# Raw-Bass fused kernel for a gated selective-scan block followed by a top-2 mixture of experts, pipelined across batches on five engines

A Trainium2 kernel in raw Bass, reviewed for correctness before it was run.

## The reference

~~~python
import numpy as np
import jax
import jax.numpy as jnp
def _softmax(x, axis=-1):
    return jax.nn.softmax(x, axis=axis)
def _gelu(x):
    return jax.nn.gelu(x, approximate=True)
def _silu(x):
    return jax.nn.silu(x)
def _sigmoid(x):
    return jax.nn.sigmoid(x)
def _layernorm(x, axis=-1, eps=1e-05):
    m = jnp.mean(x, axis=axis, keepdims=True)
    v = jnp.var(x, axis=axis, keepdims=True)
    return (x - m) / jnp.sqrt(v + eps)
def _scatter_add(tgt, idx, src, axis=0):
    return tgt.at[idx].add(src)
def _segment_sum(src, seg, n):
    return jax.ops.segment_sum(src, seg, n)
kernel_name = 'mk_flamingo_gated_d1_seqx_r8_465a3d'
def setup_inputs(seed: int=0):
    np.random.seed(seed)
    _w = jnp.asarray
    def _rec_inputs():
        import jax
        import jax.numpy as jnp
        _rk = jax.random.key(seed)
        x = 4.136e-05 + 0.9999 * jax.random.normal(jax.random.fold_in(_rk, 1), (4, 256, 256), jnp.float32)
        _lenS = 256 - jax.random.randint(jax.random.fold_in(_rk, 7), (4,), 0, max(1, 256 // 4) + 1, jnp.int32)
        _lenS2 = 256 - jax.random.randint(jax.random.fold_in(_rk, 8), (4,), 0, max(1, 256 // 4) + 1, jnp.int32)
        _ctx_1024P = jax.random.normal(jax.random.fold_in(_rk, 11), (4, 16, 128), jnp.float32)
        _ctx_1024c = jax.random.dirichlet(jax.random.fold_in(_rk, 511), 0.3 * jnp.ones((16,), jnp.float32), (4, 256))
        _ctx_1024t = jnp.einsum('bsk,bkd->bsd', _ctx_1024c, _ctx_1024P)
        _ctx_1024t = _ctx_1024t * jax.lax.rsqrt(jnp.mean(jnp.square(_ctx_1024t)) + 1e-12) * 0.953939
        ctx_1024 = -0.000292821 + 1.00034 * (_ctx_1024t + 0.3 * jax.random.normal(jax.random.fold_in(_rk, 611), (4, 256, 128), jnp.float32))
        _g = jax.random.normal(jax.random.fold_in(_rk, 9001), (2, 1), jnp.float32)
        _g = jnp.sign(_g) * jnp.maximum(jnp.abs(_g), 1.0) + (_g == 0) * 1.0
        g_xattn = _g[0]
        g_ffn = _g[1]
        return (x, ctx_1024, g_xattn, g_ffn)
    x, ctx_1024, g_xattn, g_ffn = _rec_inputs()
    def _L0_xattn_setup():
        import jax, jax.numpy as jnp
        import numpy as np
        import math
        B, L, DM = (2, 256, 128)
        DS, DC, EXP = (16, 4, 2)
        DI = EXP * DM
        DR = math.ceil(DM / 16)
        DT_MIN, DT_MAX, DT_FLOOR = (0.001, 0.1, 0.0001)
        def _ssm_forward(hidden_states, z, in_proj_w, conv_w, conv_b, x_proj_w, dt_proj_w, dt_proj_b, A_log, D):
            b = hidden_states.shape[0]
            x = jnp.einsum('ed,bld->bel', in_proj_w, hidden_states)
            xp = jnp.pad(x, ((0, 0), (0, 0), (DC - 1, 0)))
            xc = jax.lax.conv_general_dilated(xp, conv_w[:, None, :], window_strides=(1,), padding='VALID', dimension_numbers=('NCH', 'OIH', 'NCH'), feature_group_count=DI)
            u = jax.nn.silu(xc + conv_b[None, :, None])
            x_dbl = jnp.einsum('ke,bel->bkl', x_proj_w, u)
            dt_lo = x_dbl[:, :DR]
            Bm = x_dbl[:, DR:DR + DS]
            Cm = x_dbl[:, DR + DS:]
            delta = jax.nn.softplus(jnp.einsum('er,brl->bel', dt_proj_w, dt_lo) + dt_proj_b[None, :, None])
            A = -jnp.exp(A_log)
            def step(state, xs):
                d_t, B_t, C_t, u_t = xs
                dA = jnp.exp(d_t[..., None] * A)
                state = state * dA + (d_t * u_t)[..., None] * B_t[:, None, :]
                y_t = jnp.einsum('ben,bn->be', state, C_t)
                return (state, y_t)
            xs = (jnp.moveaxis(delta, -1, 0), jnp.moveaxis(Bm, -1, 0), jnp.moveaxis(Cm, -1, 0), jnp.moveaxis(u, -1, 0))
            state0 = jnp.zeros((b, DI, DS), delta.dtype)
            _, ys = jax.lax.scan(step, state0, xs)
            y = jnp.moveaxis(ys, 0, -1)
            y = y + D[None, :, None] * u
            y = y * jax.nn.silu(z)
            return jnp.swapaxes(y, 1, 2)
        key = jax.random.key(seed)
        ks = jax.random.split(key, 8)
        hidden_states = jax.random.normal(ks[0], (B, L, DM), jnp.float32)
        z = jax.random.normal(ks[1], (B, DI, L), jnp.float32)
        in_proj_w = jax.random.normal(ks[2], (DI, DM), jnp.float32) * DM ** (-0.5)
        conv_w = jax.random.normal(ks[3], (DI, DC), jnp.float32) * DC ** (-0.5)
        conv_b = jnp.zeros((DI,), jnp.float32)
        x_proj_w = jax.random.normal(ks[4], (DR + 2 * DS, DI), jnp.float32) * DI ** (-0.5)
        dt_std = DR ** (-0.5)
        dt_proj_w = jax.random.uniform(ks[5], (DI, DR), jnp.float32, -dt_std, dt_std)
        dt = jnp.exp(jax.random.uniform(ks[6], (DI,), jnp.float32) * (math.log(DT_MAX) - math.log(DT_MIN)) + math.log(DT_MIN))
        dt = jnp.clip(dt, DT_FLOOR)
        dt_proj_b = dt + jnp.log(-jnp.expm1(-dt))
        A_log = jnp.log(jnp.broadcast_to(jnp.arange(1, DS + 1, dtype=jnp.float32), (DI, DS)))
        D = jnp.ones((DI,), jnp.float32)
        return dict(hidden_states=hidden_states, z=z, in_proj_w=in_proj_w, conv_w=conv_w, conv_b=conv_b, x_proj_w=x_proj_w, dt_proj_w=dt_proj_w, dt_proj_b=dt_proj_b, A_log=A_log, D=D)
    _L0_xattn_all = _L0_xattn_setup()
    _L0_xattn_in = {k: v for k, v in _L0_xattn_all.items() if k in ('in_proj_w', 'conv_w', 'conv_b', 'x_proj_w', 'dt_proj_w', 'dt_proj_b', 'A_log', 'D')}
    del _L0_xattn_all
    def _L0_ffn_setup():
        import jax, jax.numpy as jnp
        import numpy as np
        NUM_EXPERTS = 8
        EXPERTS_PER_TOK = 2
        key = jax.random.key(seed)
        k1, k2, k3, k4, k5 = jax.random.split(key, 5)
        B, T, D, F, E = (4, 128, 256, 128, NUM_EXPERTS)
        return {'x': jax.random.normal(k1, (B, T, D), dtype=jnp.float32), 'router_w': jax.random.normal(k2, (D, E), dtype=jnp.float32) * 0.02, 'gate_proj': jax.random.normal(k3, (E, D, F), dtype=jnp.float32) * 0.02, 'up_proj': jax.random.normal(k4, (E, D, F), dtype=jnp.float32) * 0.02, 'down_proj': jax.random.normal(k5, (E, F, D), dtype=jnp.float32) * 0.02}
    _L0_ffn_all = _L0_ffn_setup()
    _L0_ffn_in = {k: v for k, v in _L0_ffn_all.items() if k in ('router_w', 'gate_proj', 'up_proj', 'down_proj')}
    del _L0_ffn_all
    return {'x': x, 'ctx_1024': ctx_1024, 'g_xattn': g_xattn, 'g_ffn': g_ffn, 'L0_xattn_in_proj_w': _L0_xattn_in['in_proj_w'], 'L0_xattn_conv_w': _L0_xattn_in['conv_w'], 'L0_xattn_conv_b': _L0_xattn_in['conv_b'], 'L0_xattn_x_proj_w': _L0_xattn_in['x_proj_w'], 'L0_xattn_dt_proj_w': _L0_xattn_in['dt_proj_w'], 'L0_xattn_dt_proj_b': _L0_xattn_in['dt_proj_b'], 'L0_xattn_A_log': _L0_xattn_in['A_log'], 'L0_xattn_D': _L0_xattn_in['D'], 'L0_ffn_router_w': _L0_ffn_in['router_w'], 'L0_ffn_gate_proj': _L0_ffn_in['gate_proj'], 'L0_ffn_up_proj': _L0_ffn_in['up_proj'], 'L0_ffn_down_proj': _L0_ffn_in['down_proj']}
def reference(x, ctx_1024, g_xattn, g_ffn, L0_xattn_in_proj_w, L0_xattn_conv_w, L0_xattn_conv_b, L0_xattn_x_proj_w, L0_xattn_dt_proj_w, L0_xattn_dt_proj_b, L0_xattn_A_log, L0_xattn_D, L0_ffn_router_w, L0_ffn_gate_proj, L0_ffn_up_proj, L0_ffn_down_proj):
    import jax
    import jax.numpy as jnp
    def _L0_xattn_ref(hidden_states, z, in_proj_w, conv_w, conv_b, x_proj_w, dt_proj_w, dt_proj_b, A_log, D):
        import jax, jax.numpy as jnp
        import numpy as np
        import math
        B, L, DM = (2, 256, 128)
        DS, DC, EXP = (16, 4, 2)
        DI = EXP * DM
        DR = math.ceil(DM / 16)
        DT_MIN, DT_MAX, DT_FLOOR = (0.001, 0.1, 0.0001)
        def _ssm_forward(hidden_states, z, in_proj_w, conv_w, conv_b, x_proj_w, dt_proj_w, dt_proj_b, A_log, D):
            b = hidden_states.shape[0]
            x = jnp.einsum('ed,bld->bel', in_proj_w, hidden_states)
            xp = jnp.pad(x, ((0, 0), (0, 0), (DC - 1, 0)))
            xc = jax.lax.conv_general_dilated(xp, conv_w[:, None, :], window_strides=(1,), padding='VALID', dimension_numbers=('NCH', 'OIH', 'NCH'), feature_group_count=DI)
            u = jax.nn.silu(xc + conv_b[None, :, None])
            x_dbl = jnp.einsum('ke,bel->bkl', x_proj_w, u)
            dt_lo = x_dbl[:, :DR]
            Bm = x_dbl[:, DR:DR + DS]
            Cm = x_dbl[:, DR + DS:]
            delta = jax.nn.softplus(jnp.einsum('er,brl->bel', dt_proj_w, dt_lo) + dt_proj_b[None, :, None])
            A = -jnp.exp(A_log)
            def step(state, xs):
                d_t, B_t, C_t, u_t = xs
                dA = jnp.exp(d_t[..., None] * A)
                state = state * dA + (d_t * u_t)[..., None] * B_t[:, None, :]
                y_t = jnp.einsum('ben,bn->be', state, C_t)
                return (state, y_t)
            xs = (jnp.moveaxis(delta, -1, 0), jnp.moveaxis(Bm, -1, 0), jnp.moveaxis(Cm, -1, 0), jnp.moveaxis(u, -1, 0))
            state0 = jnp.zeros((b, DI, DS), delta.dtype)
            _, ys = jax.lax.scan(step, state0, xs)
            y = jnp.moveaxis(ys, 0, -1)
            y = y + D[None, :, None] * u
            y = y * jax.nn.silu(z)
            return jnp.swapaxes(y, 1, 2)
        return _ssm_forward(hidden_states, z, in_proj_w, conv_w, conv_b, x_proj_w, dt_proj_w, dt_proj_b, A_log, D)
    def _L0_ffn_ref(x, router_w, gate_proj, up_proj, down_proj):
        import jax, jax.numpy as jnp
        import numpy as np
        NUM_EXPERTS = 8
        EXPERTS_PER_TOK = 2
        E, K = (NUM_EXPERTS, EXPERTS_PER_TOK)
        scores = jnp.einsum('btd,de->bte', x, router_w).astype(jnp.float32)
        routing_weights, routing_idx = jax.lax.top_k(jax.nn.softmax(scores, axis=-1), K)
        routing_weights = (routing_weights / jnp.sum(routing_weights, axis=-1, keepdims=True)).astype(x.dtype)
        onehot = jax.nn.one_hot(routing_idx, E, dtype=x.dtype)
        dispatch_mask = jnp.sum(onehot, axis=2)
        combine_weights = jnp.einsum('btke,btk->bte', onehot, routing_weights)
        dispatched = x[:, :, None, :] * dispatch_mask[..., None]
        gate = jnp.einsum('bted,edf->btef', dispatched, gate_proj)
        up = jnp.einsum('bted,edf->btef', dispatched, up_proj)
        act = jax.nn.silu(gate) * up
        expert_out = jnp.einsum('btef,efd->bted', act, down_proj)
        return jnp.einsum('bted,bte->btd', expert_out, combine_weights)
    x = x + jnp.tanh(g_xattn[0]) * _L0_xattn_ref(ctx_1024, _layernorm(x, axis=-1), L0_xattn_in_proj_w, L0_xattn_conv_w, L0_xattn_conv_b, L0_xattn_x_proj_w, L0_xattn_dt_proj_w, L0_xattn_dt_proj_b, L0_xattn_A_log, L0_xattn_D)
    x = x + jnp.tanh(g_ffn[0]) * _L0_ffn_ref(_layernorm(x, axis=-1), L0_ffn_router_w, L0_ffn_gate_proj, L0_ffn_up_proj, L0_ffn_down_proj)
    return x
_drawn_inputs = setup_inputs
def setup_inputs(seed=0):
    import zlib
    import numpy as np
    out = dict(_drawn_inputs(seed))
    spreads = {'L0_xattn_conv_b': (0.0, 0.1), 'L0_xattn_D': (1.0, 0.2)}
    factors = {'L0_xattn_dt_proj_w': 7.952,
     'L0_xattn_dt_proj_b': 3.297,
     'L0_xattn_A_log': 2.894,
     'L0_ffn_router_w': 8.0,
     'L0_ffn_gate_proj': 7.416,
     'L0_ffn_up_proj': 7.331,
     'L0_ffn_down_proj': 7.387}
    for name, (base, spread) in spreads.items():
        noise = np.random.default_rng([zlib.crc32(name.encode()), seed]).standard_normal(out[name].shape)
        drawn = base * np.exp(spread * noise) if base else spread * noise
        out[name] = jnp.asarray(drawn.astype(out[name].dtype))
    for name, factor in factors.items():
        out[name] = (out[name] * factor).astype(out[name].dtype)
    return out
~~~

## The kernel

A first version; none has passed the check yet.

The kernel folds the depthwise convolution into the input projection, runs the 16-state scan on VectorE with decays from ScalarE and inputs from GpSimd, and transposes each state through TensorE so that C can be applied per token. While batch b is scanned, batch b+1 is projected and the expert layer of batch b-1 runs in the gaps of the same 16-step loop. Every hand-off is a counting semaphore with a fixed number of uses per batch. B is broadcast over partitions by a matmul on a three-way bf16 split, which keeps close to fp32 accuracy.

~~~python
import concourse.bass as bass
from concourse import mybir
from contextlib import ExitStack
def mamba_moe_program(nc, x, ctx_t, w_in_t, conv_w_t, cols, w_x, w_dt_t, w_router, w_gate, w_up, w_down,
                      gains, consts, out):
    fp32 = mybir.dt.float32
    bf16 = mybir.dt.bfloat16
    u32 = mybir.dt.uint32
    ALU = mybir.AluOpType
    ACT = mybir.ActivationFunctionType
    P = 128
    B, L, DI = x.shape
    EC = DI // P
    TC = L // P
    DM = ctx_t.shape[0]
    TAPS = conv_w_t.shape[0] // DI
    NS = 16
    NE = w_router.shape[2]
    NP = NE // 2
    F = w_down.shape[0]
    DR = w_dt_t.shape[0]
    DT0 = 96
    XW = DT0 + DR
    PAD = TAPS - 1
    EPS = 1e-5
    assert EC == 2 and TC == 2 and DM == P and F == P and EC * L == 512
    T_USES = NS + 2
    M_USES = 4 + NS // 2
    G_USES = 1 + NP
    U_USES = 1 + 2 * NP
    RING = 4
    PCHAIN = 9
    FCHAIN = 12
    FVAR = 5
    ctx = ExitStack()
    with ctx:
        def sb(name, shape, dt=fp32):
            return ctx.enter_context(nc.sbuf_tensor(name, shape, dt))
        def bank(name):
            return ctx.enter_context(nc.psum_tensor(name, [P, 512], fp32))
        def sem(name):
            return ctx.enter_context(nc.semaphore(name))
        x_sb = sb("x_sb", [P, B, TC, DI])
        ctx_sb = sb("ctx_sb", [P, B, PAD + L])
        win_sb = sb("win_sb", [P, DI])
        convw_sb = sb("convw_sb", [P, TAPS, DI])
        wk_sb = sb("wk_sb", [P, TAPS, DI])
        cols_sb = sb("cols_sb", [P, 3 * EC + EC * NS])
        convb = cols_sb[:, 0:EC]
        dtb = cols_sb[:, EC:2 * EC]
        dcol = cols_sb[:, 2 * EC:3 * EC]
        alog = cols_sb[:, 3 * EC:3 * EC + EC * NS]
        a_exp = sb("a_exp", [P, EC * NS])
        a_neg = sb("a_neg", [P, EC, NS])
        wx_sb = sb("wx_sb", [P, EC, XW + NS])
        wdt_sb = sb("wdt_sb", [P, DI])
        router_sb = sb("router_sb", [P, EC, NE])
        gate_sb = sb("gate_sb", [P, NE, EC, F])
        up_sb = sb("up_sb", [P, NE, EC, F])
        down_sb = sb("down_sb", [P, NE, DI])
        gains_sb = sb("gains_sb", [P, 2])
        tg = sb("tg", [P, 2])
        consts_sb = sb("consts_sb", [P, P + 32 + NE + 1])
        ident = consts_sb[:, 0:P]
        pick_f = consts_sb[0:DT0, P:P + 32]
        iota = consts_sb[:, P + 32:P + 32 + NE]
        minus_half = consts_sb[:, P + 32 + NE:P + 32 + NE + 1]
        pick = sb("pick", [DT0, 32], bf16)
        diag_d = sb("diag_d", [P, EC, P])
        zst = sb("zst", [P, B * TC, 6])
        zmv = sb("zmv", [P, B * TC, 2])
        zve = sb("zve", [P, B * TC])
        zrs = sb("zrs", [P, B * TC])
        znm = sb("znm", [P, B * TC])
        sz = sb("sz", [P, TC, L])
        u = sb("u", [P, EC, L])
        xs = sb("xs", [XW, L])
        part3 = sb("part3", [DT0, L], bf16)
        rest1 = sb("rest1", [DT0, L])
        mid64 = sb("mid64", [DT0, L], bf16)
        rest2 = sb("rest2", [DT0, L])
        pre = sb("pre", [P, EC, L])
        nabs = sb("nabs", [P, EC, L])
        texp = sb("texp", [P, EC, L])
        tp1 = sb("tp1", [P, EC, L])
        tln = sb("tln", [P, EC, L])
        nfix = sb("nfix", [P, EC, L])
        sp = sb("sp", [P, EC, L])
        c_next = sb("c_next", [P, TC, NS])
        b_all = sb("b_all", [P, NS, L])
        delta = sb("delta", [P, EC, L])
        du = sb("du", [P, EC, L])
        c_t = sb("c_t", [P, TC, NS])
        dbu = sb("dbu", [P, RING, EC, L])
        h = sb("h", [P, RING, EC, L])
        acc = sb("acc", [P, TC, DI])
        yg = sb("yg", [P, TC, DI])
        x1 = sb("x1", [P, TC, DI])
        fst = sb("fst", [P, TC, 6])
        fmv = sb("fmv", [P, TC, 2])
        fve = sb("fve", [P, TC])
        frs = sb("frs", [P, TC])
        xn = sb("xn", [P, TC, DI])
        xnt = sb("xnt", [P, EC, L])
        sc = sb("sc", [P, TC, NE])
        smax = sb("smax", [P, TC])
        esc = sb("esc", [P, TC, NE])
        top = sb("top", [P, TC, 8])
        topi = sb("topi", [P, TC, 8], u32)
        topf = sb("topf", [P, TC, 8])
        tsum = sb("tsum", [P, TC])
        trec = sb("trec", [P, TC])
        hot1 = sb("hot1", [P, TC, NE])
        hot2 = sb("hot2", [P, TC, NE])
        wt = sb("wt", [P, TC, NE])
        gpre = sb("gpre", [P, NP, 2 * L])
        gs = sb("gs", [P, NP, 2 * L])
        wbc = sb("wbc", [P, NP, 2 * L])
        gw = sb("gw", [P, NP, 2 * L])
        hid = sb("hid", [P, 2, 2 * L])
        out_sb = sb("out_sb", [P, TC, DI])
        da = [bank("da0"), bank("da1")]
        tb = [bank("tb0"), bank("tb1")]
        gb, ub, ob, mb = bank("gb"), bank("ub"), bank("ob"), bank("mb")
        ld_ctx, ld_in, ld_x, ld_col = sem("ld_ctx"), sem("ld_in"), sem("ld_x"), sem("ld_col")
        ld_wx, ld_ffn = sem("ld_wx"), sem("ld_ffn")
        pad_ready, wk_ready, pick_ready = sem("pad_ready"), sem("wk_ready"), sem("pick_ready")
        aexp_ready, a_ready, diag_ready, tanh_ready = sem("aexp_ready"), sem("a_ready"), sem("diag_ready"), sem("tanh_ready")
        zchain, zrs_ready, zn_ready = sem("zchain"), sem("zrs_ready"), sem("zn_ready")
        m_full, m_read = sem("m_full"), sem("m_read")
        high_ready, pchain, texp_ready, tln_ready = sem("high_ready"), sem("pchain"), sem("texp_ready"), sem("tln_ready")
        delta_ready, du_ready, c_ready = sem("delta_ready"), sem("du_ready"), sem("c_ready")
        da_ready, dbu_ready, scan_done = sem("da_ready"), sem("dbu_ready"), sem("scan_done")
        t_full, t_read, sz_ready, x1_ready = sem("t_full"), sem("t_read"), sem("sz_ready"), sem("x1_ready")
        fchain, frs_ready, xn_ready, esc_ready = sem("fchain"), sem("frs_ready"), sem("xn_ready"), sem("esc_ready")
        w_ready, g_full, g_read, u_full, u_read = sem("w_ready"), sem("g_full"), sem("g_read"), sem("u_full"), sem("u_read")
        gs_ready, gw_ready, down_done = sem("gs_ready"), sem("gw_ready"), sem("down_done")
        out_ready, out_stored = sem("out_ready"), sem("out_stored")
        block = ctx.enter_context(nc.Block())
        @block.sync
        def _(sp_):
            sp_.dma_start(win_sb[:, :], w_in_t).then_inc(ld_in, 16)
            sp_.dma_start(convw_sb[:, :, :].rearrange("p k e -> p (k e)"),
                          conv_w_t.partition_broadcast(P)).then_inc(ld_in, 16)
            sp_.dma_start(ctx_sb[:, :, PAD:PAD + L], ctx_t).then_inc(ld_ctx, 16)
            sp_.dma_start(cols_sb[:, :], cols).then_inc(ld_col, 16)
            sp_.dma_start(consts_sb[:, :], consts).then_inc(ld_col, 16)
            sp_.dma_start(gains_sb[:, :], gains.partition_broadcast(P)).then_inc(ld_col, 16)
            sp_.dma_start(wx_sb[:, :, :], w_x).then_inc(ld_wx, 16)
            sp_.dma_start(wdt_sb[DT0:DT0 + DR, :], w_dt_t).then_inc(ld_wx, 16)
            sp_.dma_start(router_sb[:, :, :], w_router).then_inc(ld_ffn, 16)
            sp_.dma_start(gate_sb[:, :, :, :], w_gate).then_inc(ld_ffn, 16)
            sp_.dma_start(up_sb[:, :, :, :], w_up).then_inc(ld_ffn, 16)
            sp_.dma_start(down_sb[:, :, :], w_down).then_inc(ld_ffn, 16)
            def store(b):
                sp_.wait_ge(out_ready, b + 1)
                sp_.dma_start(out[b].rearrange("(c p) e -> p c e", p=P), out_sb[:, :, :]).then_inc(out_stored, 16)
            store(0)
            with sp_.Fori(1, B - 1) as b:
                store(b)
            store(B - 1)
            sp_.wait_ge(out_stored, 16 * B)
        @block.gpsimd
        def _(gp):
            gp.memset(ctx_sb[:, :, 0:PAD], 0.0).then_inc(pad_ready, 1)
            gp.wait_ge(ld_col, 48)
            gp.wait_ge(zchain, 3 * B * TC)
            gp.tensor_tensor(zrs[:, :], zve[:, :], minus_half.to_broadcast([P, B * TC]), ALU.pow)\
              .then_inc(zrs_ready, 1)
            def state_input(b, n, first):
                if n == 0:
                    gp.wait_ge(du_ready, b + 1)
                if n % 2 == 0:
                    gp.wait_ge(m_read, M_USES * b + 4 + n // 2 + 1)
                if not first or n >= RING:
                    gp.wait_ge(scan_done, NS * b + n - RING + 1)
                gp.tensor_tensor(dbu[:, n % RING, :, :], du[:, :, :],
                                 b_all[:, n, :].unsqueeze(1).to_broadcast([P, EC, L]), ALU.mult)\
                  .then_inc(dbu_ready, 1)
            def inv_std(b):
                gp.wait_ge(fchain, FCHAIN * b + FVAR)
                gp.tensor_tensor(frs[:, :], fve[:, :], minus_half.to_broadcast([P, TC]), ALU.pow)\
                  .then_inc(frs_ready, 1)
            def weigh(b, j, first):
                gp.wait_ge(gs_ready, NP * b + j + 1)
                gp.wait_ge(u_read, U_USES * b + 1 + j + 1)
                if not first:
                    gp.wait_ge(u_read, U_USES * (b - 1) + 1 + NP + j + 1)
                gp.tensor_tensor(gw[:, j, :], gs[:, j, :], wbc[:, j, :], ALU.mult).then_inc(gw_ready, 1)
            def body(b, first, ffn, ffn_first):
                for n in range(NS):
                    state_input(b, n, first)
                    if ffn and n == 4:
                        inv_std(b - 1)
                    if ffn and 11 <= n < 11 + NP:
                        weigh(b - 1, n - 11, ffn_first)
            body(0, True, False, False)
            body(1, False, True, True)
            with gp.Fori(2, B) as b:
                body(b, False, True, False)
            inv_std(B - 1)
            for j in range(NP):
                weigh(B - 1, j, False)
        @block.scalar
        def _(act):
            act.dma_start(x_sb[:, :, :, :], x.rearrange("b (c p) e -> p b c e", p=P)).then_inc(ld_x, 16)
            act.wait_ge(ld_col, 48)
            act.activation(a_exp[:, :], alog, ACT.Exp).then_inc(aexp_ready, 1)
            act.activation(tg[:, :], gains_sb[:, :], ACT.Tanh).then_inc(tanh_ready, 1)
            act.activation(pick[:, :], pick_f, ACT.Copy).then_inc(pick_ready, 1)
            def conv_silu(b, first):
                act.wait_ge(m_full, M_USES * b + 1)
                if not first:
                    act.wait_ge(du_ready, b)
                    act.wait_ge(t_full, T_USES * (b - 1) + 1)
                for c in range(EC):
                    last = act.activation(u[:, c, :], mb[:, c * L:(c + 1) * L], ACT.Silu, bias=convb[:, c:c + 1])
                last.then_inc(m_read, 1)
            def x_proj_out(b):
                act.wait_ge(m_full, M_USES * b + 2)
                act.activation(xs[:, :], mb[0:XW, 0:L], ACT.Copy).then_inc(m_read, 1)
                act.wait_ge(m_read, M_USES * b + 2)
                act.activation(part3[:, :], xs[0:DT0, :], ACT.Copy).then_inc(high_ready, 1)
            def dt_out(b):
                act.wait_ge(m_full, M_USES * b + 3)
                for c in range(EC):
                    last = act.activation(pre[:, c, :], mb[:, c * L:(c + 1) * L], ACT.Identity, bias=dtb[:, c:c + 1])
                last.then_inc(m_read, 1)
            def c_out(b, first):
                act.wait_ge(m_full, M_USES * b + 4)
                if not first:
                    act.wait_ge(c_ready, b)
                act.activation(c_next[:, :, :].rearrange("p c n -> p (c n)"), mb[:, 0:TC * NS], ACT.Copy)\
                   .then_inc(m_read, 1)
            def softplus_exp(b):
                act.wait_ge(pchain, PCHAIN * b + 6)
                act.activation(texp[:, :, :], nabs[:, :, :], ACT.Exp).then_inc(texp_ready, 1)
            def softplus_ln(b):
                act.wait_ge(pchain, PCHAIN * b + 7)
                act.activation(tln[:, :, :], tp1[:, :, :], ACT.Ln).then_inc(tln_ready, 1)
            def b_out(b, j, first):
                act.wait_ge(m_full, M_USES * b + 5 + j)
                if not first:
                    act.wait_ge(dbu_ready, NS * (b - 1) + 2 * j + 2)
                act.activation(b_all[:, 2 * j:2 * j + 2, :].rearrange("p n l -> p (n l)"), mb[:, :], ACT.Copy)\
                   .then_inc(m_read, 1)
            def decay(b, n, first):
                if n == 0:
                    act.wait_ge(delta_ready, b + 1)
                if not first or n >= 2:
                    act.wait_ge(scan_done, NS * b + n - 1)
                for c in range(EC):
                    last = act.activation(da[n % 2][:, c * L + 1:(c + 1) * L], delta[:, c, 1:L], ACT.Exp,
                                          scale=a_neg[:, c, n:n + 1])
                last.then_inc(da_ready, 1)
            def skip_term(b, first):
                act.wait_ge(t_full, T_USES * b + 1)
                if not first:
                    act.wait_ge(t_read, T_USES * b)
                act.activation(acc[:, :, :].rearrange("p c e -> p (c e)"), tb[0][:, :], ACT.Copy)\
                   .then_inc(t_read, 1)
            def z_silu(b, first):
                if first:
                    act.wait_ge(zn_ready, 1)
                    act.wait_ge(ld_x, 16)
                else:
                    act.wait_ge(t_full, T_USES * b)
                for c in range(TC):
                    k = TC * b + c
                    last = act.activation(sz[:, c, :], x_of(b)[:, c, :], ACT.Silu,
                                          bias=znm_of(b)[:, c:c + 1], scale=zrs_of(b)[:, c:c + 1])
                last.then_inc(sz_ready, 1)
            def x_of(b):
                return x_sb[:, b, :, :]
            def znm_of(b):
                return znm[:, :].rearrange("p (b c) -> p b c", c=TC)[:, b, :]
            def zrs_of(b):
                return zrs[:, :].rearrange("p (b c) -> p b c", c=TC)[:, b, :]
            def xn_out(b, first):
                act.wait_ge(g_full, G_USES * b + 1)
                if not first:
                    act.wait_ge(u_full, U_USES * b)
                act.activation(xnt[:, :, :].rearrange("p c l -> p (c l)"), gb[:, :], ACT.Copy).then_inc(g_read, 1)
            def router_exp(b):
                act.wait_ge(fchain, FCHAIN * b + FVAR + 1)
                for c in range(TC):
                    last = act.activation(esc[:, c, :], sc[:, c, :], ACT.Exp, bias=smax[:, c:c + 1])
                last.then_inc(esc_ready, 1)
            def weight_out(b, j, first):
                act.wait_ge(u_full, U_USES * b + 2 + j)
                if not first:
                    act.wait_ge(gw_ready, NP * (b - 1) + j + 1)
                act.activation(wbc[:, j, :], ub[:, :], ACT.Copy).then_inc(u_read, 1)
            def gate_out(b, j):
                act.wait_ge(g_full, G_USES * b + 2 + j)
                act.activation(gpre[:, j, :], gb[:, :], ACT.Copy).then_inc(g_read, 1)
            def gate_silu(b, j, first):
                act.wait_ge(g_read, G_USES * b + 2 + j)
                if not first:
                    act.wait_ge(gw_ready, NP * (b - 1) + j + 1)
                act.activation(gs[:, j, :], gpre[:, j, :], ACT.Silu).then_inc(gs_ready, 1)
            def body(b, first, ffn, ffn_first, proj):
                for n in range(NS):
                    decay(b, n, first)
                    if n == 1:
                        skip_term(b, first)
                    if ffn and n == 3:
                        xn_out(b - 1, ffn_first)
                    if ffn and n == 4:
                        router_exp(b - 1)
                    if ffn and 4 <= n < 4 + NP:
                        gate_out(b - 1, n - 4)
                    if ffn and 7 <= n < 7 + NP:
                        weight_out(b - 1, n - 7, ffn_first)
                    if n == 7:
                        z_silu(b, first)
                        if proj:
                            conv_silu(b + 1, False)
                        if ffn:
                            for j in range(NP):
                                gate_silu(b - 1, j, ffn_first)
                    if proj and n == 9:
                        x_proj_out(b + 1)
                    if proj and n == 10:
                        dt_out(b + 1)
                        c_out(b + 1, False)
                    if proj and n == 11:
                        softplus_exp(b + 1)
                    if proj and n == 12:
                        softplus_ln(b + 1)
                        b_out(b + 1, 0, False)
                    if proj and n == 13:
                        b_out(b + 1, 1, False)
                        b_out(b + 1, 2, False)
                    if proj and n == 14:
                        b_out(b + 1, 3, False)
                        b_out(b + 1, 4, False)
                    if proj and n == 15:
                        b_out(b + 1, 5, False)
                        b_out(b + 1, 6, False)
                        b_out(b + 1, 7, False)
            conv_silu(0, True)
            x_proj_out(0)
            dt_out(0)
            c_out(0, True)
            softplus_exp(0)
            softplus_ln(0)
            for j in range(NS // 2):
                b_out(0, j, True)
            act.wait_ge(a_ready, 1)
            body(0, True, False, False, True)
            body(1, False, True, True, True)
            with act.Fori(2, B - 1) as b:
                body(b, False, True, False, True)
            body(B - 1, False, True, False, False)
            xn_out(B - 1, False)
            router_exp(B - 1)
            for j in range(NP):
                gate_out(B - 1, j)
                gate_silu(B - 1, j, False)
            for j in range(NP):
                weight_out(B - 1, j, False)
        @block.vector
        def _(dve):
            for n in range(2):
                dve.memset(da[n][:, :], 0.0).then_inc(a_ready, 1)
            dve.wait_ge(ld_in, 32)
            dve.tensor_tensor(wk_sb[:, :, :], convw_sb[:, :, :],
                              win_sb[:, :].unsqueeze(1).to_broadcast([P, TAPS, DI]), ALU.mult).then_inc(wk_ready, 1)
            dve.wait_ge(ld_x, 16)
            for k in range(B * TC):
                dve.bn_stats(zst[:, k, :], x_sb[:, k // TC, k % TC, :]).then_inc(zchain, 1)
            for k in range(B * TC):
                dve.wait_ge(zchain, B * TC)
                dve.bn_aggr(zmv[:, k, :], zst[:, k, :]).then_inc(zchain, 1)
            for k in range(B * TC):
                dve.wait_ge(zchain, 2 * B * TC)
                dve.tensor_scalar(zve[:, k:k + 1], zmv[:, k, 1:2], EPS, None, ALU.add).then_inc(zchain, 1)
            dve.wait_ge(ld_col, 48)
            for c in range(EC):
                last = dve.tensor_scalar(diag_d[:, c, :], ident, dcol[:, c:c + 1], None, ALU.mult)
            last.then_inc(diag_ready, 1)
            dve.wait_ge(aexp_ready, 1)
            dve.tensor_scalar(a_neg[:, :, :].rearrange("p c n -> p (c n)"), a_exp[:, :], -1.0, None, ALU.mult)\
               .then_inc(a_ready, 1)
            def z_shift():
                dve.wait_ge(zrs_ready, 1)
                dve.scalar_tensor_tensor(znm[:, :], zmv[:, :, 0], -1.0, zrs[:, :], ALU.mult, ALU.mult)\
                   .then_inc(zn_ready, 1)
            def split_b(b):
                k = PCHAIN * b
                dve.wait_ge(high_ready, b + 1)
                dve.tensor_tensor(rest1[:, :], xs[0:DT0, :], part3[:, :], ALU.subtract).then_inc(pchain, 1)
                dve.wait_ge(pchain, k + 1)
                dve.tensor_copy(mid64[:, :], rest1[:, :]).then_inc(pchain, 1)
                dve.wait_ge(pchain, k + 2)
                dve.tensor_tensor(rest2[:, :], rest1[:, :], mid64[:, :], ALU.subtract).then_inc(pchain, 1)
                dve.tensor_copy(part3[32:64, :], mid64[32:64, :]).then_inc(pchain, 1)
                dve.wait_ge(pchain, k + 3)
                dve.tensor_copy(part3[64:96, :], rest2[64:96, :]).then_inc(pchain, 1)
            def softplus_abs(b):
                dve.wait_ge(m_read, M_USES * b + 3)
                dve.scalar_tensor_tensor(flat(nabs), flat(pre), -1.0, flat(pre), ALU.mult, ALU.min)\
                   .then_inc(pchain, 1)
            def softplus_one(b):
                dve.wait_ge(texp_ready, b + 1)
                dve.tensor_scalar(flat(tp1), flat(texp), 1.0, None, ALU.add).then_inc(pchain, 1)
            def softplus_fix(b):
                dve.wait_ge(pchain, PCHAIN * b + 7)
                dve.scalar_tensor_tensor(flat(nfix), flat(tp1), -1.0, flat(texp), ALU.add, ALU.subtract)\
                   .then_inc(pchain, 1)
            def softplus_sum(b):
                dve.wait_ge(tln_ready, b + 1)
                dve.scalar_tensor_tensor(flat(sp), flat(pre), 0.0, flat(tln), ALU.max, ALU.add).then_inc(pchain, 1)
            def flat(t):
                return t[:, :, :].rearrange("p c l -> p (c l)")
            def take_projections(b, first):
                dve.wait_ge(pchain, PCHAIN * b + 9)
                if not first:
                    dve.wait_ge(da_ready, NS * b)
                dve.tensor_tensor(flat(delta), flat(sp), flat(nfix), ALU.subtract).then_inc(delta_ready, 1)
                dve.wait_ge(delta_ready, b + 1)
                dve.wait_ge(m_read, M_USES * b + 1)
                if not first:
                    dve.wait_ge(dbu_ready, NS * b)
                dve.tensor_tensor(flat(du), flat(delta), flat(u), ALU.mult).then_inc(du_ready, 1)
            def take_c(b):
                dve.wait_ge(m_read, M_USES * b + 4)
                dve.tensor_copy(c_t[:, :, :], c_next[:, :, :]).then_inc(c_ready, 1)
            def scan(b, n, first):
                dve.wait_ge(da_ready, NS * b + n + 1)
                dve.wait_ge(dbu_ready, NS * b + n + 1)
                if n >= RING:
                    dve.wait_ge(t_full, T_USES * b + n - RING + 2)
                elif not first:
                    dve.wait_ge(t_full, T_USES * (b - 1) + NS + n - RING + 2)
                dve.tensor_tensor_scan(h[:, n % RING, :, :].rearrange("p c l -> p (c l)"), da[n % 2][:, :],
                                       dbu[:, n % RING, :, :].rearrange("p c l -> p (c l)"), 0.0,
                                       ALU.mult, ALU.add).then_inc(scan_done, 1)
            def add_state(b, n):
                dve.wait_ge(t_full, T_USES * b + n + 2)
                dve.wait_ge(t_read, T_USES * b + n + 1)
                if n == 0:
                    dve.wait_ge(c_ready, b + 1)
                src = tb[(n + 1) % 2]
                for c in range(TC):
                    last = dve.scalar_tensor_tensor(acc[:, c, :], src[:, c * DI:(c + 1) * DI], c_t[:, c, n:n + 1],
                                                    acc[:, c, :], ALU.mult, ALU.add)
                last.then_inc(t_read, 1)
            def gate_y(b, first):
                dve.wait_ge(t_full, T_USES * (b + 1))
                dve.wait_ge(t_read, T_USES * (b + 1) - 1)
                dve.tensor_tensor(flat(yg), tb[(NS + 1) % 2][:, :], flat(acc), ALU.mult).then_inc(t_read, 1)
                dve.wait_ge(t_read, T_USES * (b + 1))
                if first:
                    dve.wait_ge(tanh_ready, 1)
                dve.scalar_tensor_tensor(flat(x1), flat(yg), tg[:, 0:1],
                                         x_sb[:, b, :, :].rearrange("p c e -> p (c e)"), ALU.mult, ALU.add)\
                   .then_inc(x1_ready, 1)
            def row_stats(b):
                k = FCHAIN * b
                dve.wait_ge(x1_ready, b + 1)
                for c in range(TC):
                    dve.bn_stats(fst[:, c, :], x1[:, c, :]).then_inc(fchain, 1)
                dve.wait_ge(fchain, k + TC)
                for c in range(TC):
                    dve.bn_aggr(fmv[:, c, :], fst[:, c, :]).then_inc(fchain, 1)
                dve.wait_ge(fchain, k + 2 * TC)
                dve.tensor_scalar(fve[:, :], fmv[:, :, 1], EPS, None, ALU.add).then_inc(fchain, 1)
            def normalise(b):
                dve.wait_ge(frs_ready, b + 1)
                for c in range(TC):
                    last = dve.tensor_scalar(xn[:, c, :], x1[:, c, :], fmv[:, c, 0:1], frs[:, c:c + 1],
                                             ALU.subtract, ALU.mult)
                last.then_inc(xn_ready, 1)
            def router_max(b):
                dve.wait_ge(u_full, U_USES * b + 1)
                dve.tensor_copy(sc[:, :, :].rearrange("p c e -> p (c e)"), ub[:, 0:TC * NE]).then_inc(u_read, 1)
                dve.wait_ge(u_read, U_USES * b + 1)
                dve.tensor_reduce(smax[:, :], sc[:, :, :], mybir.AxisListType.X, ALU.max, negate=True)\
                   .then_inc(fchain, 1)
            def router_weights(b):
                k = FCHAIN * b + FVAR + 1
                dve.wait_ge(esc_ready, b + 1)
                for c in range(TC):
                    dve.max(top[:, c, :], esc[:, c, :]).then_inc(fchain, 1)
                dve.wait_ge(fchain, k + TC)
                for c in range(TC):
                    dve.max_index(topi[:, c, :], top[:, c, :], esc[:, c, :])
                last = dve.tensor_tensor(tsum[:, :], top[:, :, 0], top[:, :, 1], ALU.add)
                last.then_inc(fchain, 1)
                dve.wait_ge(fchain, k + TC + 1)
                dve.tensor_copy(topf[:, :, 0:2], topi[:, :, 0:2]).then_inc(fchain, 1)
                dve.reciprocal(trec[:, :], tsum[:, :])
                dve.wait_ge(fchain, k + TC + 2)
                for c in range(TC):
                    last = dve.tensor_scalar(hot1[:, c, :], iota, topf[:, c, 0:1], None, ALU.is_equal)
                last.then_inc(fchain, 1)
                dve.wait_ge(fchain, k + TC + 3)
                for c in range(TC):
                    last = dve.scalar_tensor_tensor(hot2[:, c, :], iota, topf[:, c, 1:2], hot1[:, c, :],
                                                    ALU.is_equal, ALU.add)
                last.then_inc(fchain, 1)
                dve.wait_ge(fchain, k + TC + 4)
                for c in range(TC):
                    last = dve.scalar_tensor_tensor(wt[:, c, :], esc[:, c, :], trec[:, c:c + 1], hot2[:, c, :],
                                                    ALU.mult, ALU.mult)
                last.then_inc(w_ready, 1)
            def hidden(b, j, first):
                dve.wait_ge(gw_ready, NP * b + j + 1)
                dve.wait_ge(u_full, U_USES * b + 2 + NP + j)
                if j >= 2:
                    dve.wait_ge(down_done, NP * b + j - 1)
                elif not first:
                    dve.wait_ge(down_done, NP * (b - 1) + NP - 1 + j)
                dve.tensor_tensor(hid[:, j % 2, :], ub[:, :], gw[:, j, :], ALU.mult).then_inc(u_read, 1)
            def finish(b, first):
                dve.wait_ge(down_done, NP * (b + 1))
                if not first:
                    dve.wait_ge(out_stored, 16 * b)
                dve.scalar_tensor_tensor(flat(out_sb), ob[:, :], tg[:, 1:2], flat(x1), ALU.mult, ALU.add)\
                   .then_inc(out_ready, 1)
            def body(b, first, ffn, ffn_first, proj):
                for n in range(NS):
                    scan(b, n, first)
                    if n == 0:
                        if not first:
                            add_state(b - 1, NS - 1)
                            gate_y(b - 1, ffn_first)
                            row_stats(b - 1)
                        take_c(b)
                    else:
                        add_state(b, n - 1)
                    if ffn and n == 1:
                        normalise(b - 1)
                    if ffn and n == 3:
                        router_max(b - 1)
                    if ffn and n == 4:
                        router_weights(b - 1)
                    if ffn and 10 <= n < 10 + NP:
                        hidden(b - 1, n - 10, ffn_first)
                    if ffn and n == 15:
                        finish(b - 1, ffn_first)
                    if proj and n == 8:
                        split_b(b + 1)
                    if proj and n == 9:
                        softplus_abs(b + 1)
                    if proj and n == 10:
                        softplus_one(b + 1)
                        softplus_fix(b + 1)
                    if proj and n == 12:
                        softplus_sum(b + 1)
                if proj:
                    take_projections(b + 1, False)
            split_b(0)
            softplus_abs(0)
            softplus_one(0)
            softplus_fix(0)
            softplus_sum(0)
            take_projections(0, True)
            z_shift()
            body(0, True, False, False, True)
            body(1, False, True, True, True)
            with dve.Fori(2, B - 1) as b:
                body(b, False, True, False, True)
            body(B - 1, False, True, False, False)
            last_b = B - 1
            add_state(last_b, NS - 1)
            gate_y(last_b, False)
            row_stats(last_b)
            normalise(last_b)
            router_max(last_b)
            router_weights(last_b)
            for j in range(NP):
                hidden(last_b, j, False)
            finish(last_b, False)
        @block.tensor
        def _(pe):
            def in_proj(b, first):
                if first:
                    pe.wait_ge(ld_ctx, 16)
                    pe.wait_ge(pad_ready, 1)
                    pe.wait_ge(wk_ready, 1)
                else:
                    pe.wait_ge(m_read, M_USES * b)
                for c in range(EC):
                    for k in range(TAPS):
                        last = pe.matmul(mb[:, c * L:(c + 1) * L], wk_sb[:, k, c * P:(c + 1) * P],
                                         ctx_sb[:, b, k:k + L], start=(k == 0), stop=(k == TAPS - 1))
                last.then_inc(m_full, 1)
            def x_proj(b, first):
                if first:
                    pe.wait_ge(ld_wx, 32)
                pe.wait_ge(m_read, M_USES * b + 1)
                for c in range(EC):
                    last = pe.matmul(mb[0:XW, 0:L], wx_sb[:, c, 0:XW], u[:, c, :], start=(c == 0), stop=(c == EC - 1))
                last.then_inc(m_full, 1)
            def dt_proj(b):
                pe.wait_ge(m_read, M_USES * b + 2)
                for c in range(EC):
                    last = pe.matmul(mb[:, c * L:(c + 1) * L], wdt_sb[DT0:XW, c * P:(c + 1) * P], xs[DT0:XW, :],
                                     start=True, stop=True)
                last.then_inc(m_full, 1)
            def c_proj(b):
                pe.wait_ge(m_read, M_USES * b + 3)
                for t in range(TC):
                    for c in range(EC):
                        last = pe.matmul(mb[:, t * NS:(t + 1) * NS], u[:, c, t * P:(t + 1) * P],
                                         wx_sb[:, c, XW:XW + NS], start=(c == 0), stop=(c == EC - 1))
                last.then_inc(m_full, 1)
            def b_spread(b, j, first):
                if j == 0:
                    pe.wait_ge(pchain, PCHAIN * b + 5)
                    if first:
                        pe.wait_ge(pick_ready, 1)
                pe.wait_ge(m_read, M_USES * b + 4 + j)
                for k in range(2):
                    n = 2 * j + k
                    last = pe.matmul(mb[:, k * L:(k + 1) * L], pick[:, n:n + 1].to_broadcast([DT0, P]), part3[:, :],
                                     start=True, stop=True)
                last.then_inc(m_full, 1)
            def skip_term(b, first):
                if first:
                    pe.wait_ge(ld_col, 48)
                    pe.wait_ge(diag_ready, 1)
                else:
                    pe.wait_ge(t_read, T_USES * b - 1)
                pe.wait_ge(m_read, M_USES * b + 1)
                for t in range(TC):
                    for c in range(EC):
                        o = t * DI + c * P
                        last = pe.matmul(tb[0][:, o:o + P], u[:, c, t * P:(t + 1) * P], diag_d[:, c, :],
                                         start=True, stop=True)
                last.then_inc(t_full, 1)
            def turn_state(b, n, first):
                pe.wait_ge(scan_done, NS * b + n + 1)
                if n >= 1:
                    pe.wait_ge(t_read, T_USES * b + n)
                elif not first:
                    pe.wait_ge(t_read, T_USES * b)
                for t in range(TC):
                    for c in range(EC):
                        o = t * DI + c * P
                        last = pe.transpose(tb[(n + 1) % 2][:, o:o + P], h[:, n % RING, c, t * P:(t + 1) * P], ident)
                last.then_inc(t_full, 1)
            def turn_z(b):
                pe.wait_ge(sz_ready, b + 1)
                pe.wait_ge(t_read, T_USES * b + NS)
                for t in range(TC):
                    for c in range(EC):
                        o = t * DI + c * P
                        last = pe.transpose(tb[(NS + 1) % 2][:, o:o + P], sz[:, c, t * P:(t + 1) * P], ident)
                last.then_inc(t_full, 1)
            def turn_xn(b, first):
                pe.wait_ge(xn_ready, b + 1)
                if not first:
                    pe.wait_ge(g_read, G_USES * b)
                for c in range(EC):
                    for t in range(TC):
                        last = pe.transpose(gb[:, c * L + t * P:c * L + (t + 1) * P], xn[:, t, c * P:(c + 1) * P], ident)
                last.then_inc(g_full, 1)
            def router(b, first):
                pe.wait_ge(g_read, G_USES * b + 1)
                if first:
                    pe.wait_ge(ld_ffn, 64)
                else:
                    pe.wait_ge(u_read, U_USES * b)
                for t in range(TC):
                    for c in range(EC):
                        last = pe.matmul(ub[:, t * NE:(t + 1) * NE], xnt[:, c, t * P:(t + 1) * P], router_sb[:, c, :],
                                         start=(c == 0), stop=(c == EC - 1))
                last.then_inc(u_full, 1)
            def spread_weights(b, j):
                if j == 0:
                    pe.wait_ge(w_ready, b + 1)
                pe.wait_ge(u_read, U_USES * b + 1 + j)
                for k in range(2):
                    for t in range(TC):
                        e = 2 * j + k
                        last = pe.matmul(ub[:, k * L + t * P:k * L + (t + 1) * P],
                                         wt[:, t, e:e + 1].to_broadcast([P, P]), ident, start=True, stop=True)
                last.then_inc(u_full, 1)
            def gates(b, j):
                pe.wait_ge(g_read, G_USES * b + 1 + j)
                for k in range(2):
                    for c in range(EC):
                        last = pe.matmul(gb[:, k * L:(k + 1) * L], gate_sb[:, 2 * j + k, c, :], xnt[:, c, :],
                                         start=(c == 0), stop=(c == EC - 1))
                last.then_inc(g_full, 1)
            def ups(b, j):
                pe.wait_ge(u_read, U_USES * b + 1 + NP + j)
                for k in range(2):
                    for c in range(EC):
                        last = pe.matmul(ub[:, k * L:(k + 1) * L], up_sb[:, 2 * j + k, c, :], xnt[:, c, :],
                                         start=(c == 0), stop=(c == EC - 1))
                last.then_inc(u_full, 1)
            def downs(b, j, first):
                pe.wait_ge(u_read, U_USES * b + 2 + NP + j)
                if j == 0 and not first:
                    pe.wait_ge(out_ready, b)
                for k in range(2):
                    for t in range(TC):
                        e = 2 * j + k
                        last = pe.matmul(ob[:, t * DI:(t + 1) * DI], hid[:, j % 2, k * L + t * P:k * L + (t + 1) * P],
                                         down_sb[:, e, :], start=(e == 0 and t == 0), stop=(e == NE - 1),
                                         skip_group_check=True)
                last.then_inc(down_done, 1)
            def body(b, first, ffn, ffn_first, proj):
                if not first:
                    turn_z(b - 1)
                skip_term(b, first)
                for n in range(NS):
                    turn_state(b, n, first)
                    if proj and n == 0:
                        in_proj(b + 1, False)
                    if ffn and n == 1:
                        turn_xn(b - 1, ffn_first)
                    if ffn and n == 2:
                        router(b - 1, ffn_first)
                    if ffn and 2 <= n < 2 + NP:
                        gates(b - 1, n - 2)
                    if ffn and 5 <= n < 5 + NP:
                        spread_weights(b - 1, n - 5)
                    if ffn and 9 <= n < 9 + NP:
                        ups(b - 1, n - 9)
                    if ffn and 11 <= n < 11 + NP:
                        downs(b - 1, n - 11, ffn_first)
                    if proj and n == 7:
                        x_proj(b + 1, False)
                    if proj and n == 8:
                        dt_proj(b + 1)
                    if proj and n == 9:
                        c_proj(b + 1)
                    if proj and n == 10:
                        b_spread(b + 1, 0, False)
                    if proj and n == 11:
                        b_spread(b + 1, 1, False)
                        b_spread(b + 1, 2, False)
                    if proj and n == 12:
                        b_spread(b + 1, 3, False)
                        b_spread(b + 1, 4, False)
                    if proj and n == 13:
                        b_spread(b + 1, 5, False)
                        b_spread(b + 1, 6, False)
                    if proj and n == 14:
                        b_spread(b + 1, 7, False)
            in_proj(0, True)
            x_proj(0, True)
            dt_proj(0)
            c_proj(0)
            for j in range(NS // 2):
                b_spread(0, j, True)
            body(0, True, False, False, True)
            body(1, False, True, True, True)
            with pe.Fori(2, B - 1) as b:
                body(b, False, True, False, True)
            body(B - 1, False, True, False, False)
            last_b = B - 1
            turn_z(last_b)
            turn_xn(last_b, False)
            router(last_b, False)
            for j in range(NP):
                gates(last_b, j)
            for j in range(NP):
                spread_weights(last_b, j)
            for j in range(NP):
                ups(last_b, j)
                if j >= 1:
                    downs(last_b, j - 1, False)
            downs(last_b, NP - 1, False)
def kernel(x, ctx_1024, g_xattn, g_ffn, L0_xattn_in_proj_w, L0_xattn_conv_w, L0_xattn_conv_b, L0_xattn_x_proj_w,
           L0_xattn_dt_proj_w, L0_xattn_dt_proj_b, L0_xattn_A_log, L0_xattn_D, L0_ffn_router_w, L0_ffn_gate_proj,
           L0_ffn_up_proj, L0_ffn_down_proj):
    import numpy as np
    import concourse.bacc as bacc
    from concourse.bass_utils import run_bass_kernel_spmd
    P = 128
    def arr(a):
        return np.asarray(a)
    def by_partition(a):
        a = arr(a)
        return np.swapaxes(a.reshape((a.shape[0] // P, P) + a.shape[1:]), 0, 1)
    xw = arr(L0_xattn_x_proj_w)
    ns = arr(L0_xattn_A_log).shape[1]
    dr = arr(L0_xattn_dt_proj_w).shape[1]
    dt_rows, b_rows, c_rows = xw[:dr], xw[dr:dr + ns], xw[dr + ns:]
    gap = np.zeros((32 - ns, xw.shape[1]), xw.dtype)
    w_x = np.concatenate([b_rows, gap, b_rows, gap, b_rows, gap, dt_rows, c_rows], 0).T
    ne = arr(L0_ffn_router_w).shape[1]
    consts = np.zeros((P, P + 32 + ne + 1), np.float32)
    consts[:, :P] = np.eye(P)
    consts[:, P:P + 32] = np.tile(np.eye(32), (P // 32, 1))
    consts[:, P + 32:P + 32 + ne] = np.arange(ne)
    consts[:, P + 32 + ne] = -0.5
    data = {
        "x": arr(x),
        "ctx_t": np.transpose(arr(ctx_1024), (2, 0, 1)),
        "w_in_t": arr(L0_xattn_in_proj_w).T,
        "conv_w_t": arr(L0_xattn_conv_w).T.reshape(-1),
        "cols": np.concatenate([by_partition(L0_xattn_conv_b), by_partition(L0_xattn_dt_proj_b),
                                by_partition(L0_xattn_D), by_partition(L0_xattn_A_log).reshape(P, -1)], 1),
        "w_x": by_partition(w_x),
        "w_dt_t": arr(L0_xattn_dt_proj_w).T,
        "w_router": by_partition(L0_ffn_router_w),
        "w_gate": np.transpose(arr(L0_ffn_gate_proj).reshape(ne, -1, P, P), (2, 0, 1, 3)),
        "w_up": np.transpose(arr(L0_ffn_up_proj).reshape(ne, -1, P, P), (2, 0, 1, 3)),
        "w_down": np.transpose(arr(L0_ffn_down_proj), (1, 0, 2)),
        "gains": np.concatenate([arr(g_xattn), arr(g_ffn)]),
        "consts": consts,
    }
    nc = bacc.Bacc("TRN2", target_bir_lowering=False, num_devices=1)
    arrays, args = {}, {}
    for name, a in data.items():
        a = np.ascontiguousarray(a)
        arrays[f"in_{name}"] = a
        args[name] = nc.dram_tensor(f"in_{name}", a.shape, mybir.dt.from_np(a.dtype), kind="ExternalInput").ap()
    out = nc.dram_tensor("out", data["x"].shape, mybir.dt.float32, kind="ExternalOutput").ap()
    mamba_moe_program(nc, out=out, **args)
    r = run_bass_kernel_spmd(nc, [arrays], core_ids=[0])
    return r.results[0]["out"]
~~~

## The check

The check is the build for the chip, then a run in the instruction-level simulator with its race detector on. The run must end, and the outputs must be finite and agree with the reference within bounds. The ways it can end:

A. it passes
B. a data race: two accesses to the same memory (SBUF, PSUM or DRAM) that nothing orders, a PSUM bank conflict among them
C. a semaphore race: a wait that different increments can meet, or an increment or clear that is not ordered with a wait and can change what the wait sees
D. deadlock or hang: instructions wait on each other for ever, whether the build finds the cycle, the simulator stops, or the run times out
E. NaN or inf turns up in an output or on the way
F. wrong values: finite, but they differ from the reference by more than the check allows
G. a read of memory that was never written or still holds another tile's data, or an access out of bounds
H. the build refuses the kernel: no space, an operand or instruction that the hardware rules do not allow, or a check of the builder such as low-precision accumulation
I. the chip stops the program with an error

## The review, before the run

**Semaphore counts per batch**
- `pchain`: five in `split_b`, then abs, one, fix and sum, which makes 9 = `PCHAIN`.
- `fchain`: 2+2+1 in `row_stats`, one in `router_max`, then 2+1+1+1+1, which makes 12 = `FCHAIN`.
- `t_full` and `t_read`: skip, 16 states and gate, which makes 18.
- `m_*` is 4+8 = 12, `g_*` is 1+4, and `u_*` is 1+4+4.
- The loops cover batches 0 to 3 once on every engine, including GpSimd's `Fori(2, B)` and the shorter ranges elsewhere.

**Semaphores raised by two engines**
- `t_read` is raised by ScalarE once and by VectorE 17 times. ScalarE's skip copy waits `t_read, T_USES * b`, and `add_state(b, 0)` waits for that copy, so the order is total.
- `u_read` is raised by VectorE and ScalarE. TensorE's `spread_weights` and `ups` wait for each count before they refill `ub`, so its order is also fixed.

**PSUM: eight banks, all used**
- `da`: decay n waits `scan_done, NS * b + n - 1`, which means scan n-2 has finished with that bank. Columns 0 and 256 keep their memset zero, which restarts the scan for each channel chunk.
- `tb`: state n waits `T_USES * b + n`, the read of the previous use of that bank. `turn_z` and the next skip wait for 16 and 17 of the old batch, which are states 14 and 15.
- `mb`, `gb` and `ub` are strict fill/read handshakes. `ob` is guarded by `out_ready`.
- `downs` sets `start` only for `e == 0 and t == 0`. By the Trainium skill's PSUM page, that clears the whole bank's bits, so the unflagged t=1 matmul overwrites and later ones accumulate.

**SBUF reuse**
- `h` ring: `n - RING + 2` is exactly `turn_state(n-4)`. `dbu` waits for scan n-4.
- `u`: `conv_silu` waits for `du_ready` and the skip matmul. Earlier `m_full` waits cover `x_proj` and `c_proj`.
- `b_all`, `delta`, `du`, `wbc`, `gs`, `gw`, `hid`, `xnt` and `out_sb` each have a wait on their last reader.
- `pre`, `texp` and `tln` have no direct wait. ScalarE passed `delta_ready, b + 1` at decay 0, after VectorE's last read of them.
- Total SBUF is about 160 KiB per partition.

**Doubtful wait**
`act.wait_ge(a_ready, 1)` is met by the first `da` memset, although `a_neg` is the third increment. The first decay also waits `delta_ready, 1`. VectorE raises that after `a_neg` in its in-order stream, so `a_neg` and both memsets are covered.

**Same-engine reads after writes**
`trec` and `topi` carry no increment of their own. The later `hot2` and `tsum` increments come from later instructions on the same engine and are waited for.

**Deadlock**
- VectorE at n=8 needs ScalarE's `x_proj_out` at n=9, which needs scan 7 and TensorE n=7.
- VectorE at n=10 needs `texp` from ScalarE n=11 (scan 9) and `hidden(0)`. The latter needs `ups(0)` at TensorE n=9 and `weigh(0)` at GpSimd n=11 (scan 7).
- TensorE n=13 needs `b_out(5)` at ScalarE n=15, which needs scan 13.
- Every edge points to work already released. The tail order also closes, with `downs` one behind `ups`.

**Values**
- Tap k reads column l+k over three zero columns, which matches the causal convolution.
- z takes x rows as channels, and `turn_z` transposes it correctly.
- The softplus correction removes the rounding of 1+e.
- Top-2 renormalised softmax equals `esc` over the two largest. Unselected experts get weight zero.
- No unwritten memory is read: gap rows of `xs` come from zero weights, and only `topf` 0:2 is used.

**Least trust**
This goes to builder acceptance rather than ordering: `ALU.pow` in a GpSimd `tensor_tensor`, the K=8 matmul at partition 96, and zero-step stationary operands. The TensorE skill page allows row tiles at 96. The other two are supported by no line shown and contradicted by none.

Chances: A 0.66, B 0.05, C 0.04, D 0.05, E 0.02, F 0.06, G 0.02, H 0.09, I 0.01.

Forecast: A

## The result

The version passed the check.

## Why

The check passed on its one run. No run with a part left out is shown, so the reasons below come from the code, and every slip named is not run.

**First decay.** `act.wait_ge(a_ready, 1)` is weaker than it looks. The two `da` memsets make the first two increments of `a_ready`, and the scaling that writes `a_neg` makes the third. One wait that protects the read is `act.wait_ge(delta_ready, b + 1)` in `decay` at n = 0. VectorE raises that from `take_projections(0, True)`, later in its own in-order stream than all three. Moving the `a_neg` line below `take_projections` would let `decay` read `a_neg` before it is written.

**Expert statistics against the scan.** At n = 1 VectorE stands at `normalise(b - 1)` and waits for `frs_ready`. GpSimd raises it in `inv_std`, placed after `state_input(b, 4, ...)`. That call waits for `NS * b + n - RING + 1`, which is 16b + 1, so of this batch's scans only scan 0 must be done. With `inv_std` at n = 6 the wait would be 16b + 3. Scan 2 lies behind `normalise` in VectorE's order, so the two engines would wait on each other for ever.

**Transpose banks.** `turn_state` for n ≥ 1 waits for `T_USES * b + n`. That covers the skip copy and states 0 to n-2. For n ≥ 2 the same bank held state n-2, and VectorE's order covers that read a second time: `add_state` for n-2 stands ahead of scan n, for which `turn_state` also waits. At n = 1 the count itself is needed. One count less would let TensorE write `tb[0]` while ScalarE still copies the skip term, which is a PSUM conflict.

**Expert tail.** `ups(3)` waits for `u_read` 8 of its batch: the router copy, four `weight_out` and `hidden` 0 to 2. `hidden(2)` waits for `down_done, NP * b + j - 1`, which is `downs(0)`. The tail places `downs(last_b, j - 1, False)` after each `ups` from the second on, so `downs(0)` comes before `ups(2)`. With all `ups` first, `ups(3)` would wait on `hidden(2)`, and `hidden(2)` on a `downs` queued behind `ups(3)`.

**Accumulation in `ob`.** Both 256-column halves share a bank, and `start=(e == 0 and t == 0)` fires once per batch. By the Trainium skill's PSUM page, a start clears the written bits of the whole bank in the quadrants it writes. A start on both halves would therefore clear the first half's bits, and expert 1 would overwrite expert 0's sum there.

**B split.** `rest1` reads all of `part3` and raises `pchain`. The copy into `part3[32:64, :]` comes after the wait for k + 2, and the copy into `part3[64:96, :]` after k + 3. The bf16 parts therefore do not overwrite values still needed, and `pick` sums rows n, 32+n and 64+n. Dropping the two lower parts would leave only bf16 accuracy in B.

**Scan reset.** Columns 0 and 256 of each `da` bank keep the memset zero, because `decay` starts at `c * L + 1`. Writing the whole chunk would carry channel chunk 0's final state into chunk 1.

**What stays open.** The run shows that the builder accepted `ALU.pow` on GpSimd, the K = 8 matmul at partition 96 and the zero-step stationary operands. It does not show how close the outputs came to the bounds, other input draws, or more than one trip of the loops `Fori(2, B - 1)`, since B is 4. The sync engine's `Fori(1, B - 1)` and GpSimd's `Fori(2, B)` ran two each.

## On a chip

The Trainium skill's ScalarE page describes Exp and the other functions as table fits with error budgets (400 ULP for exp). How those errors would move the scan or a near-tied expert choice on silicon is not run. Nothing shown gives a chip run of this kernel.

## The review in hindsight

The forecast was right. Two steps carried it. One did not stop at the weak `a_ready, 1` wait but followed ScalarE to `delta_ready` and VectorE's program order, which covers `a_neg` and both memsets. The other counted `t_read`, `u_read` and `pchain` per batch and named the earlier use behind the waits on the `tb` banks.

The deadlock section is thinner than its conclusion. "Every edge points to work already released" follows a handful of edges, all from n = 8 onward. It leaves out the tight early one: `normalise` at VectorE n = 1 against `inv_std` behind GpSimd's `state_input(b, 4, ...)`. That edge holds because `state_input` at n = 4 needs no scan past scan 0. The tail is called closed "with `downs` one behind `ups`", without the numbers that make this placement necessary.

The reuse list also omits `part3` and `xs`, which three engines share. They are safe through `high_ready`, `pchain` and the `m_full` chain.

The 0.09 on a build refusal was fair for operand forms that no printed line confirmed, and the run settled it.

## What to carry to other kernels

When one counting semaphore is raised by several instructions, find which increment meets each wait. If the wait is too low, look for another wait on the same engine, ahead of the read, that covers the same write. In a software-pipelined loop over several in-order engines, check each cross-engine wait against everything queued ahead of its producer, including the early steps and the tail. When two accumulation groups on disjoint columns are open at once in one PSUM bank and quadrant, check that only the first matmul issued there carries the start flag.
